# A change to a kernel

A Trainium2 kernel in raw Bass. Each change is traced through the code before it is run; then its result is given, and at the end why.

## The kernel

This version passes the check below. Parts that the changes do not touch are left out, as marked.

~~~python
from contextlib import ExitStack
import concourse.bass as bass
from concourse import mybir
F32 = mybir.dt.float32
I32 = mybir.dt.int32
ALU = mybir.AluOpType
ACT = mybir.ActivationFunctionType
AX = mybir.AxisListType
P = 128
BANK = 512
LN_EPS = 1e-5
class Steps:
    def __init__(self, sem):
        self.sem, self.n = sem, 0
class Chain:
    def __init__(self, eng, steps):
        self.eng, self.steps, self.sem = eng, steps, steps.sem
    @property
    def n(self):
        return self.steps.n
    def link(self, ins):
        self.steps.n += 1
# ... lines 23 to 29 left out
def moe_ffn(nc, rep, cst, mem, banks, NT, NE, F):
    D = P
# ... lines 32 to 35 left out
    XN, XNT = mem["XN"], mem["XNT"]
    xsort, ysort = mem["xsort"][rep], mem["ysort"]
    NB = 4
    HEAD = MAXT % NB + NB
    ident, before, ones, gw, gb = cst["ident"], cst["before"], cst["ones"], cst["gw"], cst["gb"]
    with ExitStack() as ctx:
        def sb(name, shape, dt=F32):
            return ctx.enter_context(nc.sbuf_tensor(f"{name}_{rep}", shape, dt))
# ... lines 44 to 61 left out
        first = sb("first", [P, NT])
# ... lines 63 to 87 left out
        G = sb("G", [P, NT, D])
# ... lines 89 to 126 left out
        with nc.Block() as block:
# ... lines 128 to 141 left out
            def _(gp):
                gp.iota(xr[:, :, D], [[P, NT]], base=0, channel_multiplier=1, allow_small_or_imprecise_dtypes=True)
                gp.wait_ge(var_ready, 1)
                gp.tensor_tensor(rstd[:], vare[:], cst["neghalf"][:, 0:1].to_broadcast([P, NT]), ALU.pow).then_inc(rstd_ready, 1)
# ... lines 146 to 157 left out
            def _(pe):
# ... lines 159 to 165 left out
                for t in range(NT):
                    if t % 4 == 0:
                        pe.wait_ge(xnT_ready, t // 4 + 1)
                    mm = pe.matmul(pR[:, t * NE:(t + 1) * NE], XNT[:, t * P:(t + 1) * P], gw[:], start=True, stop=True)
                mm.then_inc(gate_done, 1)
# ... lines 171 to 183 left out
                def up(t, s):
# ... lines 185 to 187 left out
                    for j in range(FC):
                        mm = pe.matmul(pH[s % 2][:, j * P:(j + 1) * P], w1s[:, s, j * P:(j + 1) * P],
                                       xT[:, bass.ds(t, 1), :], start=True, stop=True)
                    mm.then_inc(h_psum, 1)
                def tile_products(t, s):
# ... lines 193 to 198 left out
                    for j in range(FC):
                        mm = pe.matmul(pY[s % 2][:, 0:D], hT[:, s % 2, j, :], W2[:, bass.ds(e, 1), j, :],
                                       start=(j == 0), stop=(j == FC - 1))
                    mm.then_inc(y_psum, 1)
# ... lines 203 to 220 left out
            def _(ve):
# ... lines 222 to 228 left out
                ve.tensor_scalar(vare[:], mv[:, :, 1], LN_EPS, None, ALU.add).then_inc(var_ready, 1)
                ve.wait_ge(rstd_ready, 1)
                for t in range(NT):
                    ve.tensor_scalar(xr[:, t, 0:D], X[:, t, :], mv[:, t, 0:1], rstd[:, t:t + 1],
                                     ALU.subtract, ALU.mult).then_inc(xn_ready, 1)
                def ebc(ap):
                    return ap.unsqueeze(2).to_broadcast([P, NT, NE])
                ch.step(ve.memset(zero[:], 0.0))
                ve.wait_ge(gate_done, 1)
                ch.step(ve.tensor_tensor(lg[:], pR[:, 0:NT * NE].rearrange("p (t e) -> p t e", e=NE),
                                         gb[:].unsqueeze(1).to_broadcast([P, NT, NE]), ALU.add))
# ... lines 240 to 242 left out
                ch.step(ve.tensor_reduce(den[:], ex[:], AX.X, ALU.add))
                ch.step(ve.reciprocal(rden[:], den[:]))
                ch.step(ve.tensor_tensor(pb[:], ex[:], ebc(rden[:]), ALU.mult))
                ch.step(ve.tensor_reduce(pmax[:], pb[:], AX.X, ALU.max))
                ve.tensor_scalar(wtok[:], pmax[:], 0.5, None, ALU.mult)
                ch.step(ve.tensor_tensor(pb[:], pb[:], ebc(pmax[:]), ALU.is_ge))
                ch.step(ve.tensor_tensor(pb[:], pb[:], cst["falling"][:].unsqueeze(1).to_broadcast([P, NT, NE]), ALU.mult))
                ch.step(ve.tensor_reduce(first[:], pb[:], AX.X, ALU.max))
                ve.tensor_tensor(onehot[:], pb[:], ebc(first[:]), ALU.is_equal).then_inc(onehot_ready, 1)
# ... lines 252 to 254 left out
                ch.step(ve.tensor_tensor_scan(cum[:, 1:1 + NE * NT], tot[:].rearrange("p e t -> p (e t)"), zero[:], 0.0, ALU.add, ALU.add))
                C = cum[:, 1:1 + NE * NT].rearrange("p (e t) -> p e t", t=NT)
                ends, starts = C[:, :, NT - 1], cum[:, 0:NE * NT].rearrange("p (e t) -> p e t", t=NT)[:, :, 0]
                ch.step(ve.tensor_tensor(cnt[:], ends, starts, ALU.subtract))
                ch.step(ve.tensor_tensor(over[:], cnt[:].unsqueeze(2).to_broadcast([P, NE, NT]),
                                         cst["tilestart"][:].unsqueeze(1).to_broadcast([P, NE, NT]), ALU.is_gt))
                ch.step(ve.tensor_reduce(ntile[:], over[:], AX.X, ALU.add))
                ch.step(ve.memset(tend[:, 0:1], 0.0))
                ch.step(ve.tensor_tensor_scan(tend[:, 1:1 + NE], ntile[:], zero[:, 0:NE], 0.0, ALU.add, ALU.add))
                ch.step(ve.scalar_tensor_tensor(goff[:], tend[:, 0:NE], float(P), starts, ALU.mult, ALU.subtract))
                ch.step(ve.tensor_tensor(base[:], C, tot[:], ALU.subtract))
                ch.step(ve.tensor_tensor(base[:], base[:], goff[:].unsqueeze(2).to_broadcast([P, NE, NT]), ALU.add))
                ch.step(ve.tensor_tensor(slot[:], pRank[:, 0:NT * NE].rearrange("p (t e) -> p t e", e=NE),
                                         base[:].rearrange("p e t -> p t e"), ALU.add))
                ch.step(ve.tensor_tensor(slot[:], slot[:], onehot[:], ALU.mult))
                ch.step(ve.tensor_reduce(posf[:], slot[:], AX.X, ALU.add))
                ve.tensor_copy(pos[:], posf[:]).then_inc(pos_ready, 1)
                ch.step(ve.tensor_tensor(past[:], cst["tileno"][:].unsqueeze(2).to_broadcast([P, MAXT, NE]),
                                         tend[:, 1:1 + NE].unsqueeze(1).to_broadcast([P, MAXT, NE]), ALU.is_ge))
                ch.step(ve.tensor_reduce(eoff[:], past[:], AX.X, ALU.add))
# ... lines 275 to 284 left out
                def take_y(t, s):
                    ve.wait_ge(y_psum, t + 1)
                    ve.tensor_tensor(Y[:, bass.ds(t, 1), :], pY[s % 2][:, 0:D], b2t[:, bass.ds(t, 1), :], ALU.add).then_inc(y_ready, 1)
# ... lines 288 to 302 left out
                for t in range(NT):
                    if t % 4 == 0:
                        ve.wait_ge(gathered[t // 4], 16)
                    ve.scalar_tensor_tensor(X[:, t, :], G[:, t, :], wtok[:, t:t + 1], X[:, t, :], ALU.mult, ALU.add)
def layernorm(ve, gp, X, XN, t, ch, var_ready, rstd_ready, xn_ready, neghalf, NT):
    if ve is not None:
# ... lines 309 to 314 left out
        ve.tensor_scalar(t["vare"][:], t["mv"][:, :, 1], LN_EPS, None, ALU.add).then_inc(var_ready, 1)
        ve.wait_ge(rstd_ready, 1)
        for n in range(NT):
            ve.tensor_scalar(XN[:, n, :], X[:, n, :], t["mv"][:, n, 0:1], t["rstd"][:, n:n + 1],
                             ALU.subtract, ALU.mult).then_inc(xn_ready, 1)
    if gp is not None:
        gp.wait_ge(var_ready, 1)
        gp.tensor_tensor(t["rstd"][:], t["vare"][:], neghalf[:, 0:1].to_broadcast([P, NT]), ALU.pow)\
          .then_inc(rstd_ready, 1)
def attn_project(nc, cst, mem, banks, B, L, NH):
    NT, NG, TB = B * L // P, B * L // BANK, 4
    DK = P // NH
    X, XN, XNT = mem["X"], mem["XN"], mem["XNT"]
    QT, KT, KBT, K, KB, V, VB, VP = (mem[n] for n in ("QT", "KT", "KBT", "K", "KB", "V", "VB", "VP"))
    ident = cst["ident"]
    TAPS, PAD = cst["convw"].shape[2], VP.shape[2] - L
    with ExitStack() as ctx:
        def sb(name, shape, dt=F32):
            return ctx.enter_context(nc.sbuf_tensor(f"a_{name}", shape, dt))
# ... lines 334 to 336 left out
        PRE = [sb(f"PRE{w}", [P, B, TAPS - 1 + L]) for w in range(3)]
        CV = [sb(f"CV{w}", [P, B, L]) for w in range(3)]
# ... lines 339 to 359 left out
        raw_src = [QT[:], KT[:], None]
        ring = banks[2:6]
        with nc.Block() as block:
            @block.tensor
            def _(pe):
# ... lines 365 to 380 left out
                for t in range(NT):
                    mm = pe.matmul(banks[7][:, t * NH:(t + 1) * NH], XNT[:, t * P:(t + 1) * P], cst["wb"][:], start=True, stop=True)
                mm.then_inc(beta_psum, 1)
                pe.wait_ge(proj_taken, 3 * NG)
                for w in range(3):
                    for g in range(NG):
                        i = w * NG + g
                        pe.wait_ge(silu_ready, w * B + g * BANK // L + 1)
                        if i >= 4:
                            pe.wait_ge(raw_taken, i - 3)
                        for t in range(TB):
                            n = g * TB + t
                            if w < 2:
                                src = raw_src[w][:, n * P:(n + 1) * P]
                            else:
                                b, o = n * P // L, n * P % L
                                src = VP[:, b, PAD + o:PAD + o + P]
                            tr = pe.transpose(ring[i % 4][:, t * P:(t + 1) * P], src, ident[:])
                        tr.then_inc(raw_psum, 1)
                pe.wait_ge(raw_taken, 3 * NG)
                for w, src in enumerate((Q, K, KB)):
                    pe.wait_ge(norm_ready, w + 1)
                    for g in range(NG):
# ... lines 404 to 406 left out
                        for t in range(TB):
                            tr = pe.transpose(ring[i % 4][:, t * P:(t + 1) * P], src[:, g * TB + t, :], ident[:])
                        tr.then_inc(nT_psum, 1)
            @block.scalar
            def _(act):
# ... lines 412 to 414 left out
                for w in range(3):
                    for c in range(NG):
                        i = w * NG + c
                        act.wait_ge(proj_psum, i + 1)
                        b, o = c * BANK // L, c * BANK % L
# ... lines 420 to 422 left out
                for w, dst in enumerate((QT[:].rearrange("p (b l) -> p b l", b=B), KT[:].rearrange("p (b l) -> p b l", b=B), VP[:, :, PAD:PAD + L])):
                    for b in range(B):
                        act.wait_ge(conv_ready, w * B + b + 1)
                        act.activation(dst[:, b, :], CV[w][:, b, :], ACT.Silu).then_inc(silu_ready, 1)
# ... lines 427 to 436 left out
                act.wait_ge(ss_ready, 2)
                act.activation(rn[:], ss[:], ACT.Sqrt).then_inc(rn_ready, 1)
                for w, dst in enumerate((QT, KT, KBT)):
                    for g in range(NG):
                        act.wait_ge(nT_psum, w * NG + g + 1)
                        act.activation(dst[:, g * BANK:(g + 1) * BANK], ring[(w * NG + g) % 4][:], ACT.Copy).then_inc(nT_taken, 1)
            @block.gpsimd
            def _(gp):
                layernorm(None, gp, X, XN, ln, None, var_ready, rstd_ready, xn_ready, cst["neghalf"], NT)
                gp.wait_ge(beta_ready, 1)
                gp.wait_ge(raw_taken, 3 * NG)
                gp.tensor_tensor(VB[:].rearrange("p t (h d) -> p (t h) d", h=NH), V[:].rearrange("p t (h d) -> p (t h) d", h=NH),
                                 beta[:].rearrange("p t h -> p (t h)").unsqueeze(2).to_broadcast([P, NT * NH, DK]), ALU.mult).then_inc(vb_ready, 1)
            @block.vector
            def _(ve):
                ch = Chain(ve, cst["dve_steps"])
                for w in range(3):
                    ve.memset(PRE[w][:, :, 0:TAPS - 1], 0.0)
                ve.memset(VP[:, :, 0:PAD], 0.0)
                layernorm(ve, None, X, XN, ln, ch, var_ready, rstd_ready, xn_ready, None, NT)
                for w in range(3):
                    ve.wait_ge(proj_taken, (w + 1) * NG)
                    for k in range(TAPS):
                        for b in range(B):
                            src, cw = PRE[w][:, b, k:k + L], cst["convw"][:, w, k:k + 1]
                            if k == 0:
                                ins = ve.tensor_scalar(CV[w][:, b, :], src, cw, None, ALU.mult)
                            else:
                                ve.wait_ge(ch.sem, ch.n - B + 1)
                                ins = ve.scalar_tensor_tensor(CV[w][:, b, :], src, cw, CV[w][:, b, :], ALU.mult, ALU.add)
                            if k == TAPS - 1:
                                ins.then_inc(conv_ready, 1)
                            else:
                                ch.link(ins)
                        if k == TAPS - 2:
                            ch.wait()
                ve.wait_ge(beta_exp, 1)
                ch.step(ve.tensor_scalar(eb[:], eb[:], 1.0, None, ALU.add))
                ve.reciprocal(beta[:], eb[:]).then_inc(beta_ready, 1)
                for w in range(2):
                    ve.wait_ge(sq_ready, NG * (w + 1))
                    ch.step(ve.tensor_reduce(ss[:, w, :, :], SQ[w][:].rearrange("p t (h d) -> p t h d", h=NH), AX.X, ALU.add))
                    ve.tensor_scalar(ss[:, w, :, :], ss[:, w, :, :], 1e-6, None, ALU.add).then_inc(ss_ready, 1)
                ve.wait_ge(rn_ready, 1)
                ch.step(ve.reciprocal(rn[:], rn[:]))
                ve.wait_ge(raw_taken, 2 * NG)
                ve.wait_ge(beta_ready, 1)
                def bc(ap):
                    return ap.rearrange("p t h -> p (t h)").unsqueeze(2).to_broadcast([P, NT * NH, DK])
                def heads(ap):
                    return ap.rearrange("p t (h d) -> p (t h) d", h=NH)
                ve.tensor_tensor(heads(Q[:]), heads(Q[:]), bc(rn[:, 0, :, :]), ALU.mult).then_inc(norm_ready, 1)
                ve.tensor_tensor(heads(K[:]), heads(K[:]), bc(rn[:, 1, :, :]), ALU.mult).then_inc(norm_ready, 1)
                ve.wait_ge(norm_ready, 2)
                ve.tensor_tensor(heads(KB[:]), heads(K[:]), bc(beta[:]), ALU.mult).then_inc(norm_ready, 1)
def attn_delta(nc, cst, mem, banks, B, L, NH):
    C = 32
    NT, TB, DK = B * L // P, 4, P // NH
    CT = P // C
    TH = NT // B
    NG = NT // TB
    QT, KT, KBT, K, KB, VB, VP = (mem[n] for n in ("QT", "KT", "KBT", "K", "KB", "VB", "VP"))
    FS, FL, DEL = (mem[n] for n in ("FS", "FL", "DEL"))
    PAD = VP.shape[2] - L
# ... lines 501 to 507 stand in the diff
        def sem(name):
            return ctx.enter_context(nc.semaphore(f"d_{name}"))
        ATP = sb("ATP", [P, NG, BANK])
        TP = sb("TP", [P, NG, BANK])
        TMP = sb("TMP", [P, 2, BANK])
        TT = sb("TT", [P, 2, BANK])
        BD = sb("BD", [P, 4, TB * NH, P])
        WT = sb("WT", [P, NT * P])
        UT = sb("UT", [P, 2, BANK])
        U = sb("U", [P, NT, P])
        SB = sb("SB", [P, B, P])
        FLP = mem["XN"][:].rearrange("p (b t) c -> p b (t c)", b=B)
        TAP = sb("TAP", [P, L])
        bd_zero, sb_zero = sem("bd_zero"), sem("sb_zero")
        at_psum, at_ready = sem("at_psum"), sem("at_ready")
        t_ready = sem("t_ready")
        bd_ready = sem("bd_ready")
        tt_psum, tt_ready = sem("tt_psum"), sem("tt_ready")
        z_psum, z_ready = sem("z_psum"), sem("z_ready")
        tz_psum = sem("tz_psum")
        wt_psum, wt_ready = sem("wt_psum"), sem("wt_ready")
        ut_psum, ut_ready = sem("ut_psum"), sem("ut_ready")
        u0_psum, u0_ready = sem("u0_psum"), sem("u0_ready")
        m_psum, m_ready = sem("m_psum"), sem("m_ready")
        ws_psum = sem("ws_psum")
        u_ready = sem("u_ready")
        s_psum, s_ready = sem("s_psum"), sem("s_ready")
        o_psum, o_taken = sem("o_psum"), sem("o_taken")
# ... lines 536 to 541 stand in the diff
            return blocks(ap).unsqueeze(2).to_broadcast([P, TB * NH, CT, C])
        def product(pe, bank, lhs, slot):
            for t in range(TB):
                for a in range(NH):
                    mm = pe.matmul(bank[a * C:(a + 1) * C, t * P:(t + 1) * P], lhs(t, a), BD[:, slot, t * NH + a, :], start=True, stop=True)
            return mm
        def o_bank(b, t):
            return banks[4 + 2 * b + t % 2]
        with nc.Block() as block:
            @block.tensor
            def _(pe):
                for g in range(NG):
                    if g >= 2:
                        pe.wait_ge(at_ready, g - 1)
                    for t in range(TB):
                        for c in range(CT):
                            for h in range(NH):
                                rows, cols = slice(h * DK, (h + 1) * DK), slice((g * TB + t) * P + c * C, (g * TB + t) * P + (c + 1) * C)
                                mm = pe.matmul(banks[6 + g % 2][h * C:(h + 1) * C, t * P + c * C:t * P + (c + 1) * C],
                                               KT[rows, cols], KBT[rows, cols], start=True, stop=True)
                    mm.then_inc(at_psum, 1)
                def transposes(i):
                    pe.wait_ge(t_ready, i + 1)
                    if i >= 2:
                        pe.wait_ge(*((tt_ready, i - 1) if i - 2 < STEPS else (bd_ready, i - 1)))
                    for t in range(TB):
                        tr = pe.transpose(banks[2 + i % 2][:, t * P:(t + 1) * P], TP[:, i % NG, t * P:(t + 1) * P], cst["ident"][:])
                    tr.then_inc(tt_psum, 1)
                def second(i):
                    pe.wait_ge(z_ready, i + 1)
                    pe.wait_ge(tt_ready, i + 1)
                    if i >= 2:
                        pe.wait_ge(t_ready, NG + i - 1)
                    product(pe, banks[4 + i % 2], lambda t, a: TT[:, i % 2, t * P + a * C:t * P + (a + 1) * C], 2 + i % 2).then_inc(tz_psum, 1)
                for i in range(STEPS):
                    transposes(i)
                    pe.wait_ge(bd_ready, i + 1)
                    if i < NG:
                        pe.wait_ge(at_ready, i + 1)
                    if i >= 2:
                        pe.wait_ge(z_ready, i - 1)
                    product(pe, banks[i % 2], lambda t, a: ATP[:, i % NG, t * P + a * C:t * P + (a + 1) * C], i % 2).then_inc(z_psum, 1)
                    if i > 0:
                        second(i - 1)
                second(STEPS - 1)
                def u0(g):
                    pe.wait_ge(ut_ready, g + 1)
# ... lines 589 to 597 stand in the diff
                        pe.wait_ge(ut_ready, g)
                    if g >= 2:
                        pe.wait_ge(u0_ready, g - 1)
                    product(pe, banks[6], lambda t, a: VB[:, g * TB + t, a * DK:(a + 1) * DK], g % 2).then_inc(ut_psum, 1)
                    product(pe, banks[7], lambda t, a: KB[:, g * TB + t, a * DK:(a + 1) * DK], g % 2).then_inc(wt_psum, 1)
                    if g > 0:
# ... lines 604 to 624 stand in the diff
                    rows = slice(c * C, (c + 1) * C)
                    for b in range(B):
                        cols = slice((b * TH + t) * P + c * C, (b * TH + t) * P + (c + 1) * C)
                        i = n * B + b
                        if n > 0:
                            pe.wait_ge(s_ready, i - B + 1)
                        pe.matmul(banks[b][rows, 0:P], WT[:, cols], SB[:, b, :], start=True, stop=True).then_inc(ws_psum, 1)
                        if c == 0 and t >= 2:
                            pe.wait_ge(o_taken, (t - 2) * B + b + 1)
                        pe.matmul(o_bank(b, t)[rows, 0:P], QT[:, cols], SB[:, b, :], start=True, stop=True)
                        if t > 0:
                            mm = intra(b, t - 1, c)
                            if c == CT - 1:
                                mm.then_inc(o_psum, 1)
                    for b in range(B):
                        tile, i = b * TH + t, n * B + b
                        pe.wait_ge(u_ready, i + 1)
                        pe.matmul(banks[2 + b][:, 0:P], K[rows, tile, :], U[rows, tile, :], start=(n == 0),
                                  stop=(n == L // C - 1), skip_group_check=True).then_inc(s_psum, 1)
                for b in range(B):
                    for h in range(NH):
                        mm = intra(b, TH - 1, h)
                    mm.then_inc(o_psum, 1)
            @block.scalar
            def _(act):
                for g in range(NG):
                    act.wait_ge(at_psum, g + 1)
                    act.activation(ATP[:, g, :], banks[6 + g % 2][:], ACT.Copy, scale=-1.0).then_inc(at_ready, 1)
                act.wait_ge(bd_zero, 1)
                for i in range(STEPS):
                    act.wait_ge(t_ready, i + 1)
                    if i >= 2:
                        act.wait_ge(z_psum, i - 1)
                    for a in range(NH):
                        cp = act.activation(spread_dst(i % 2, a), blocks(TP[a * C:(a + 1) * C, i % NG, :]), ACT.Copy)
                    cp.then_inc(bd_ready, 1)
                    act.wait_ge(tt_psum, i + 1)
                    if i >= 2:
                        act.wait_ge(tz_psum, i - 1)
                    act.activation(TT[:, i % 2, :], banks[2 + i % 2][:], ACT.Copy).then_inc(tt_ready, 1)
                for g in range(NG):
                    i = STEPS + g
                    act.wait_ge(tt_psum, i + 1)
                    if g < 2:
                        act.wait_ge(z_psum, i - 1)
                    else:
                        act.wait_ge(wt_psum, g - 1)
                    for a in range(CT):
                        cp = act.activation(spread_dst(g % 2, a), blocks(banks[2 + i % 2][a * C:(a + 1) * C, :]), ACT.Copy)
                    cp.then_inc(bd_ready, 1)
                    act.wait_ge(wt_psum, g + 1)
                    act.activation(WT[:, g * BANK:(g + 1) * BANK], banks[7][:], ACT.Copy).then_inc(wt_ready, 1)
                for t in range(TH):
                    for b in range(B):
                        act.wait_ge(o_psum, t * B + b + 1)
                        act.activation(DEL[:, b * TH + t, :], o_bank(b, t)[:, 0:P], ACT.Copy).then_inc(o_taken, 1)
            @block.gpsimd
            def _(gp):
                gp.memset(BD[:, 0:2, :, :].rearrange("p s m c -> p (s m c)"), 0.0).then_inc(bd_zero, 1)
                gp.memset(SB[:], 0.0).then_inc(sb_zero, 1)
                f = cst["firl"]
                n = 0
                for k in range(POOL_TAPS):
                    for b in range(B):
                        lag = KL - 1 - k
                        src, coef = VP[:, b, PAD - lag:PAD - lag + L], f[:, k:k + 1].to_broadcast([P, L])
                        if n > 0:
                            gp.wait_ge(pool_fir, n)
                        gp.tensor_tensor(FLP[:, b, :] if k == 0 else TAP[:], src, coef, ALU.mult).then_inc(pool_fir, 1)
                        n += 1
                        if k > 0:
                            gp.wait_ge(pool_fir, n)
                            gp.tensor_tensor(FLP[:, b, :], FLP[:, b, :], TAP[:], ALU.add).then_inc(pool_fir, 1)
                            n += 1
# ... lines 699 to 717 stand in the diff
                for g in range(NG):
                    ve.wait_ge(at_ready, g + 1)
                    tmp = TMP[:, g % 2, :]
                    if g >= 2:
                        ve.wait_ge(t_ready, g - 1)
                    ch.step(ve.tensor_tensor(blocks(tmp), blocks(ATP[:, g, :]), stacked(cst["t2mask"][:]), ALU.mult))
                    ch.step(ve.tensor_tensor(blocks(tmp), blocks(tmp), stacked(cst["istack"][:]), ALU.add))
                    ve.transpose(TP[:, g, :], tmp).then_inc(t_ready, 1)
                def add(i):
                    ve.wait_ge(tz_psum, i + 1)
                    ve.wait_ge(t_ready, i + 1)
                    ve.tensor_tensor(TP[:, i % NG, :], TP[:, i % NG, :], banks[4 + i % 2][:], ALU.add).then_inc(t_ready, 1)
                for i in range(STEPS):
                    ve.wait_ge(z_psum, i + 1)
                    if i >= 2:
                        ve.wait_ge(tz_psum, i - 1)
                    mask = cst["quarter"][:, i // NG, :].rearrange("p (a n) -> p a n", n=C).unsqueeze(1).to_broadcast([P, TB * NH, CT, C])
                    ve.tensor_tensor(BD[:, 2 + i % 2, :, :].rearrange("p s (a n) -> p s a n", n=C), all_blocks(banks[i % 2][:]), mask, ALU.mult).then_inc(z_ready, 1)
                    if i > 0:
                        add(i - 1)
                add(STEPS - 1)
# ... lines 739 to 745 stand in the diff
                    ve.tensor_copy(UT[:, g % 2, :], banks[6][:]).then_inc(ut_ready, 1)
# ... lines 747 to 757 stand in the diff
                    rows = slice(c * C, (c + 1) * C)
                    for b in range(B):
                        tile, i = b * TH + t, n * B + b
                        ve.wait_ge(ws_psum, i + 1)
                        ve.tensor_tensor(U[rows, tile, :], U[rows, tile, :], banks[b][rows, 0:P], ALU.subtract).then_inc(u_ready, 1)
                    for b in range(B):
# ... lines 764 to 773 stand in the diff
    NT, NG, TB, DK = B * L // P, B * L // BANK, 4, P // NH
    NB, NP = 4, NH // 2
    X, XNT, V, VP, FS, FL, DEL = (mem[n] for n in ("X", "XNT", "V", "VP", "FS", "FL", "DEL"))
    PAD = VP.shape[2] - L
    R = 2 * NB * NH
    ident = cst["ident"]
    with ExitStack() as ctx:
        def sb(name, shape, dt=F32):
            return ctx.enter_context(nc.sbuf_tensor(f"m_{name}", shape, dt))
        def sem(name):
            return ctx.enter_context(nc.semaphore(f"m_{name}"))
        FSt, FLt = sb("FSt", [P, NT, P]), sb("FLt", [P, NT, P])
        DELT = sb("DELT", [P, NT * P])
        SQ = sb("SQ", [P, 2, NB, TB, P])
        SQM = sb("SQM", [P, TB, P])
        ms = sb("ms", [P, NT, NB, NH])
        ST = sb("ST", [P, NT, 2, NB, NH])
        STT = sb("STT", [R, NT * P])
        G = sb("G", [P, 2, NP, BANK])
        lg = sb("lg", [P, NT, NH, NB])
        mx = sb("mx", [P, NT, NH])
        ex = sb("ex", [P, NT, NH, NB])
        MIX = sb("MIX", [P, NT, P])
        TMP = sb("TMP", [P, TB, P])
        PM = sb("PM", [P, 2, TB, P])
        PT = sb("PT", [P, TB, P])
        os_ = sb("os", [P, NT, NH])
        ro = sb("ro", [P, NT, NH])
        OT = sb("OT", [P, 2, BANK])
        pool_step = sem("pool_step")
        tr_psum, tr_taken = sem("tr_psum"), sem("tr_taken")
        sq_ready, sq_read = sem("sq_ready"), sem("sq_read")
        ms_ready, rms_ready = sem("ms_ready"), sem("rms_ready")
        st_psum, st_taken = sem("st_psum"), sem("st_taken")
        gate_psum, gelu_ready = sem("gate_psum"), sem("gelu_ready")
        logit_psum, logit_read = sem("logit_psum"), sem("logit_read")
        shifted, exp_done = sem("shifted"), sem("exp_done")
        weights_ready, pool_mix = sem("weights_ready"), sem("pool_mix")
        mix_ready, mixsq_ready, os_ready, ro_ready = sem("mix_ready"), sem("mixsq_ready"), sem("os_ready"), sem("ro_ready")
        o_ready = sem("o_ready")
        oT_psum, oT_taken = sem("oT_psum"), sem("oT_taken")
        out_psum, x_added = sem("out_psum"), sem("x_added")
        tok = [FSt, FLt, DEL, V]
        def by_chan(br, c):
            b, o = c * BANK // L, c * BANK % L
            if br == 2:
                return DELT[:, c * BANK:(c + 1) * BANK]
            if br == 3:
                return VP[:, b, PAD + o:PAD + o + BANK]
            return (FS, FL)[br][:, b, o:o + BANK]
        def tiles(c):
            return slice(c * TB, (c + 1) * TB)
        with nc.Block() as block:
            @block.tensor
            def _(pe):
                def branches(c):
                    for br in range(3):
                        i = c * 3 + br
                        if i >= 2:
                            pe.wait_ge(tr_taken, i - 1)
                        for t in range(TB):
                            n = c * TB + t
                            src = DEL[:, n, :] if br == 2 else (FS, FL)[br][:, n * P // L, n * P % L:n * P % L + P]
                            tr = pe.transpose(banks[i % 2][:, t * P:(t + 1) * P], src, ident[:])
# ... lines 838 to 845 left out
                def gate(c):
                    cols = slice(c * BANK, (c + 1) * BANK)
                    pe.wait_ge(tr_taken, 3 * c + 3)
                    for hp in range(NP):
# ... lines 850 to 857 left out
                        pe.matmul(bank[:], cst["w1x"][:], XNT[:, cols], start=True, stop=False)
# ... lines 859 to 861 left out
                        pe.matmul(bank[:], cst["wst"][:, hp, :], STT[:, cols], start=False, stop=True).then_inc(gate_psum, 1)
                def logits(c):
# ... lines 864 to 866 left out
                    for t in range(TB):
                        for hp in range(NP):
                            o = t * NH * NB + hp * 2 * NB
                            mm = pe.matmul(banks[3][:, o:o + 2 * NB], G[:, c % 2, hp, t * P:(t + 1) * P], cst["w2bd"][:], start=True, stop=True)
                    mm.then_inc(logit_psum, 1)
                def output(c):
# ... lines 873 to 882 left out
                    for t in range(TB):
                        mm = pe.matmul(banks[0][:, t * P:(t + 1) * P], OT[:, c % 2, t * P:(t + 1) * P], cst["wo"][:], start=True, stop=True)
                    mm.then_inc(out_psum, 1)
# ... lines 886 to 896 left out
            def _(act):
                dst = [FSt[:].rearrange("p t c -> p (t c)"), FLt[:].rearrange("p t c -> p (t c)"), DELT[:]]
                def branches(c):
                    for k, br in enumerate((2, 3, 0, 1)):
                        if br < 2:
                            i = c * 3 + br
                            act.wait_ge(tr_psum, i + 1)
                            act.activation(dst[br][:, c * BANK:(c + 1) * BANK], banks[i % 2][:], ACT.Copy).then_inc(tr_taken, 1)
# ... lines 905 to 910 left out
                    act.activation(dst[2][:, c * BANK:(c + 1) * BANK], banks[i % 2][:], ACT.Copy).then_inc(tr_taken, 1)
# ... lines 912 to 915 left out
                def rows(c):
# ... lines 917 to 941 left out
                rows(0)
# ... lines 943 to 947 left out
                rows(1)
                gelu(0)
                rows(2)
# ... lines 951 to 953 left out
                rows(3)
# ... lines 955 to 968 left out
            def weight(c, br):
                return ex[:, tiles(c), :, :].rearrange("p t h b -> p (t h) b")[:, :, br:br + 1].to_broadcast([P, TB * NH, DK])
            @block.gpsimd
            def _(gp):
                ch = Chain(gp, Steps(pool_step))
                for c in range(NG):
# ... lines 975 to 978 left out
                    gp.tensor_tensor(h3(pm), h3(DEL[:, tiles(c), :]), weight(c, 2), ALU.mult)
                    ch.step(gp.tensor_tensor(h3(PT[:]), h3(V[:, tiles(c), :]), weight(c, 3), ALU.mult))
                    gp.tensor_tensor(pm, pm, PT[:], ALU.add).then_inc(pool_mix, 1)
                    gp.wait_ge(pool_mix, c + 1)
                    gp.wait_ge(os_ready, c + 1)
                    gp.tensor_tensor(ro[:, tiles(c), :], os_[:, tiles(c), :],
                                     cst["neghalf"][:, 0:1].to_broadcast([P, TB * NH]).rearrange("p (t h) -> p t h", t=TB), ALU.pow).then_inc(ro_ready, 1)
            @block.vector
            def _(ve):
                ch = Chain(ve, cst["dve_steps"])
                def stats(c):
                    for k, br in enumerate((2, 3, 0, 1)):
# ... lines 991 to 994 left out
                        ve.tensor_reduce(ms[:, tiles(c), br, :], SQ[:, c % 2, k, :, :].rearrange("p t (h d) -> p t h d", h=NH), AX.X, ALU.add).then_inc(sq_read, 1)
                    ve.wait_ge(sq_read, (c + 1) * NB)
                    m = ms[:, tiles(c), :, :].rearrange("p t b h -> p (t b h)")
                    ve.tensor_scalar(m, m, 1.0 / DK, 1e-8, ALU.mult, ALU.max).then_inc(ms_ready, 1)
                flat = [P, TB * NH, NB]
                def by_row(ap):
                    return ap.unsqueeze(2).to_broadcast(flat)
                def logits(c):
# ... lines 1003 to 1005 left out
                    ve.tensor_tensor(l, banks[3][:, 0:TB * NH * NB].rearrange("p (r b) -> p r b", b=NB),
                                     cst["gb2"][:].unsqueeze(1).to_broadcast(flat), ALU.add).then_inc(logit_read, 1)
                    ve.wait_ge(logit_read, c + 1)
                    ch.step(ve.tensor_tensor(lg[:, tiles(c), :, :], lg[:, tiles(c), :, :],
                                             cst["rtemp"][:].unsqueeze(1).unsqueeze(3).to_broadcast([P, TB, NH, NB]), ALU.mult))
                    ch.step(ve.tensor_reduce(m, l, AX.X, ALU.max))
                    ve.tensor_tensor(l, l, by_row(m), ALU.subtract).then_inc(shifted, 1)
                def mix(c):
# ... lines 1014 to 1016 left out
                    ch.step(ve.tensor_reduce(m, e, AX.X, ALU.add))
                    ch.step(ve.reciprocal(m, m))
                    ch.step(ve.tensor_tensor(e, e, by_row(m), ALU.mult))
                    fl = ex[:, tiles(c), :, :].rearrange("p t h b -> p t (h b)")
                    ch.step(ve.tensor_tensor(fl, fl, cst["floor"][:].rearrange("p h b -> p (h b)").unsqueeze(1).to_broadcast([P, TB, NH * NB]), ALU.max))
                    ch.step(ve.tensor_reduce(m, e, AX.X, ALU.add))
                    ch.step(ve.reciprocal(m, m))
                    ve.tensor_tensor(e, e, by_row(m), ALU.mult).then_inc(weights_ready, 1)
                    ve.wait_ge(weights_ready, c + 1)
                    M = MIX[:, tiles(c), :]
                    ve.tensor_tensor(h3(M), h3(FSt[:, tiles(c), :]), weight(c, 0), ALU.mult)
                    ch.step(ve.tensor_tensor(h3(TMP[:]), h3(FLt[:, tiles(c), :]), weight(c, 1), ALU.mult))
                    ch.step(ve.tensor_tensor(M, M, TMP[:], ALU.add))
                    ve.wait_ge(pool_mix, c + 1)
                    ve.tensor_tensor(M, M, PM[:, c % 2, :, :], ALU.add).then_inc(mix_ready, 1)
                def mean_square(c):
                    ve.wait_ge(mixsq_ready, c + 1)
                    o = os_[:, tiles(c), :].rearrange("p t h -> p (t h)")
                    ch.step(ve.tensor_reduce(o, h3(SQM[:]), AX.X, ALU.add))
                    ve.tensor_scalar(o, o, 1.0 / DK, 1e-5, ALU.mult, ALU.add).then_inc(os_ready, 1)
                def normalise(c):
                    ve.wait_ge(ro_ready, c + 1)
                    ve.wait_ge(mix_ready, c + 1)
                    M = MIX[:, tiles(c), :]
                    ve.tensor_tensor(h3(M), h3(M), ro[:, tiles(c), :].rearrange("p t h -> p (t h)").unsqueeze(2).to_broadcast([P, TB * NH, DK]), ALU.mult).then_inc(o_ready, 1)
                def add_x(c):
                    ve.wait_ge(out_psum, c + 1)
                    ve.tensor_tensor(X[:, tiles(c), :], X[:, tiles(c), :], banks[0][:].rearrange("p (t c) -> p t c", c=P), ALU.add).then_inc(x_added, 1)
# ... lines 1045 to 1059 left out
def attn_consts(nc, cst, a, banks, NH, pad_zero):
    C, DK, NB, NP = 32, P // NH, 4, NH // 2
    HID = P
    U_ = a["L0_attn_gW1"].shape[1]
    with ExitStack() as ctx:
        def sb(name, shape, dt=F32):
            return ctx.enter_context(nc.sbuf_tensor(f"c_{name}", shape, dt))
# ... lines 1067 to 1075 left out
        with nc.Block() as block:
            @block.sync
            def _(sp):
                def ld(dst, src):
                    sp.dma_start(dst, src).then_inc(loaded, 16)
# ... lines 1081 to 1095 left out
                for h in range(NH):
                    ld(onrep[h * DK:(h + 1) * DK, :], a["L0_attn_onorm_w"].rearrange("(d o) -> d o", o=1))
# ... lines 1098 to 1100 left out
                stat = gw1[HID:HID + 3 * NB * DK, :].rearrange("(b k d) u -> k d b u", b=NB, k=3)
                for h in range(NH):
                    rows, cols = slice(h * DK, (h + 1) * DK), slice(h % 2 * U_, (h % 2 + 1) * U_)
                    for k, dst in enumerate((wm, wr, wx)):
                        ld(dst[rows, :, h // 2, cols], stat[k])
                    ld(wbr[rows, :, h // 2, cols], gw1[HID + 3 * NB * DK:, :].rearrange("(b d) u -> d b u", b=NB))
                sp.wait_ge(pad_zero, 32)
            @block.gpsimd
            def _(gp):
                n = [0]
                def sel_(dst, src, op, base, pattern, cm, last=False):
                    gp.wait_ge(step, n[0])
                    gp.affine_select(out=dst, in_=src, compare_op=op, fill=0.0, base=base, pattern=pattern,
# ... lines 1114 to 1130 left out
                sel_(v, v, ALU.is_ge, 0, [[0, 64], [-DK, NH]], 1)
                sel_(v, v, ALU.is_ge, DK - 1, [[0, 64], [DK, NH]], -1)
# ... lines 1133 to 1135 left out
                sel_(cst["mmask"][:], cst["blk"][:], ALU.is_ge, 0, [[1, P]], -1)
# ... lines 1137 to 1146 left out
            def _(ve):
# ... lines 1148 to 1152 left out
                for i, dst in enumerate((cst["t2mask"], cst["istack"])):
                    ve.tensor_reduce(dst[:], full[:, i, :].rearrange("p (b c) -> p c b", c=C), AX.X, ALU.add)
# ... lines 1155 to 1158 left out
                ve.tensor_scalar(cst["wo"][:], cst["wo"][:], onrep[:, 0:1], None, ALU.mult)
                ve.wait_ge(ps, 1)
                for i in range(2):
                    w = wbr[:].rearrange("p b n u -> p (b n u)")[:, i * BANK:(i + 1) * BANK]
                    ve.scalar_tensor_tensor(w, banks[i][:], 1.0 / DK, w, ALU.mult, ALU.add)
                ve.tensor_copy(cst["wst"][:].rearrange("p n u -> p (n u)"), banks[2][0:8 * NH, 0:NP * P])
            @block.tensor
            def _(pe):
# ... lines 1167 to 1170 left out
                for i in range(8):
                    w = (wr, wx)[i // NB]
                    mm = pe.matmul(banks[2][0:8 * NH, 0:NP * P], sel[:, i, :, :].rearrange("p b h -> p (b h)"),
                                   w[:, i % NB, :, :].rearrange("p n u -> p (n u)"), start=(i == 0), stop=(i == 7))
                mm.then_inc(ps, 1)
def program(nc, a):
    x, out = a["L0_attn_x"], a["out"]
    B, L, D = x.shape
    NT = B * L // P
    NE, _, F = a["L0_ffn_w1"].shape
    FC = F // P
    MAXT = NT + NE - 1
    NH = a["L0_attn_Wb"].shape[1]
    with ExitStack() as ctx:
        def sb(name, shape, dt=F32):
            return ctx.enter_context(nc.sbuf_tensor(name, shape, dt))
        def sem(name):
            return ctx.enter_context(nc.semaphore(name))
        banks = [ctx.enter_context(nc.psum_tensor(f"bank{i}", [P, BANK], F32)) for i in range(8)]
        X = sb("X", [P, NT, D])
        XN = sb("XN", [P, NT, D])
        XNT = sb("XNT", [P, NT * P])
        b1rows = sb("b1rows", [NE * FC, P])
        b1T = sb("b1T", [P, NE, FC])
        cst = {
# ... lines 1196 to 1199 left out
            "blk": sb("blk", [P, P]), "mmask": sb("mmask", [P, P]),
            "quarter": sb("quarter", [P, 4, P]), "t2mask": sb("t2mask", [P, 32]), "istack": sb("istack", [P, 32]),
            "wqkv": sb("wqkv", [P, 3, P]), "convw": sb("convw", [P, 3, 4]), "wb": sb("wb", [P, NH]),
            "firs": sb("firs", [P, a["L0_attn_fir_s"].shape[2]]), "firl": sb("firl", [P, a["L0_attn_fir_l"].shape[2]]),
# ... lines 1204 to 1252 left out
        with ExitStack() as attn:
            PAD = a["L0_attn_fir_l"].shape[2] - 1
            def ab(name, shape):
                mem[name] = attn.enter_context(nc.sbuf_tensor(name, shape, F32))
            ab("VP", [P, B, PAD + L])
            for name in ("FS", "FL"):
                ab(name, [P, B, L])
            for name in ("V", "DEL"):
                ab(name, [P, NT, P])
            with ExitStack() as delta:
                def db(name, shape):
                    mem[name] = delta.enter_context(nc.sbuf_tensor(name, shape, F32))
                for name in ("QT", "KT", "KBT"):
# ... lines 1266 to 1268 left out
                attn_project(nc, cst, mem, banks, B, L, NH)
                attn_delta(nc, cst, mem, banks, B, L, NH)
            attn_mix(nc, cst, mem, banks, B, L, NH)
# ... lines 1272 to 1281 left out
def kernel(**inputs):
# ... lines 1283 to 1287 left out
    for name in _INS:
        v = np.ascontiguousarray(inputs[name])
        arrays["in_" + name] = v
        aps[name] = nc.dram_tensor("in_" + name, v.shape, mybir.dt.from_np(v.dtype), kind="ExternalInput").ap()
    aps["out"] = nc.dram_tensor("out_0", inputs['L0_attn_x'].shape, F32, kind="ExternalOutput").ap()
# ... lines 1293 to 1295 left out
~~~

## The check

Each version is built for the chip and then run in the instruction-level simulator with its race detector on. The run must end, and the outputs must be finite and agree with the reference within bounds. A version can fail by a data race, a semaphore race, a deadlock, NaN or inf, wrong values, a read of memory that it has not written, or a refusal by the build. The simulator fills memory that was never written with NaN and refuses most reads of bytes that still belong to an earlier tile.

## Change 1, to the kernel above

~~~diff
--- before.py
+++ after.py
@@ -501,7 +501,7 @@
     NL = 4
     STEPS = NL * NG
     KL = cst["firl"].shape[1]
-    POOL_TAPS = 16
+    POOL_TAPS = 22
     with ExitStack() as ctx:
         def sb(name, shape, dt=F32):
             return ctx.enter_context(nc.sbuf_tensor(f"d_{name}", shape, dt))
@@ -536,6 +536,7 @@
         fir_step, pool_fir = sem("fir_step"), sem("pool_fir")
         def spread_dst(slot, a):
             return BD[a * C:(a + 1) * C, slot, :, a * C:(a + 1) * C]
+        M = [BD[:, 2, :, :], BD[:, 3, :, :]] + [m[:].rearrange("p g (s c) -> p (g s) c", c=P) for m in (ATP, TP)]
         def blocks(ap):
             return ap.rearrange("p (s n) -> p s n", n=C)
         def all_blocks(ap):
@@ -589,9 +590,23 @@
                     for t in range(TB):
                         tr = pe.transpose(banks[g % 2][:, t * P:(t + 1) * P], UT[:, g % 2, t * P:(t + 1) * P], cst["ident"][:])
                     tr.then_inc(u0_psum, 1)
+                def scores(g):
+                    for h in range(NH):
+                        n = g * NH + h
+                        rows = slice(h * DK, (h + 1) * DK)
+                        if n >= 2:
+                            pe.wait_ge(m_ready, n - 1)
+                        for t in range(TB):
+                            cols = slice((g * TB + t) * P, (g * TB + t + 1) * P)
+                            mm = pe.matmul(banks[4 + n % 2][:, t * P:(t + 1) * P], KT[rows, cols], QT[rows, cols], start=True, stop=True)
+                        mm.then_inc(m_psum, 1)
+                transposes(STEPS)
+                pe.wait_ge(t_ready, NG + STEPS)
                 for g in range(NG):
                     i = STEPS + g
-                    transposes(i)
+                    scores(g)
+                    if g + 1 < NG:
+                        transposes(i + 1)
                     pe.wait_ge(bd_ready, i + 1)
                     if g >= 1:
                         pe.wait_ge(wt_ready, g)
@@ -604,21 +619,12 @@
                         u0(g - 1)
                 u0(NG - 1)
                 pe.wait_ge(u0_ready, NG)
-                for g in range(NG):
-                    for h in range(NH):
-                        rows = slice(h * DK, (h + 1) * DK)
-                        if g >= 1:
-                            pe.wait_ge(m_ready, (g - 1) * NH + h + 1)
-                        for t in range(TB):
-                            cols = slice((g * TB + t) * P, (g * TB + t + 1) * P)
-                            mm = pe.matmul(banks[h][:, t * P:(t + 1) * P], KT[rows, cols], QT[rows, cols], start=True, stop=True)
-                        mm.then_inc(m_psum, 1)
                 pe.wait_ge(m_ready, NG * NH)
                 pe.wait_ge(wt_ready, NG)
                 pe.wait_ge(sb_zero, 1)
                 def intra(b, t, h):
                     tile = b * TH + t
-                    return pe.matmul(o_bank(b, t)[:, h * DK:(h + 1) * DK], BD[:, tile // TB, tile % TB * NH + h, :],
+                    return pe.matmul(o_bank(b, t)[:, h * DK:(h + 1) * DK], M[tile // TB][:, tile % TB * NH + h, :],
                                      U[:, tile, h * DK:(h + 1) * DK], start=False, stop=True, skip_group_check=True)
                 for n in range(L // C):
                     c, t = n % CT, n // CT
@@ -699,19 +705,21 @@
             @block.vector
             def _(ve):
                 ch = Chain(ve, cst["dve_steps"])
+                H = L // 2
+                pieces = [(b, slice(o, o + H)) for b in range(B) for o in (0, H)]
                 taps = [(FS, cst["firs"], 0, k) for k in range(cst["firs"].shape[1])] + \
                        [(FL, cst["firl"], POOL_TAPS, k) for k in range(POOL_TAPS, KL)]
+                steps = [(tap, piece) for tap in taps for piece in pieces]
                 done = [0]
                 def fir(count):
-                    for dst, f, first, k in taps[done[0]:done[0] + count]:
-                        for b in range(B):
-                            lag = f.shape[1] - 1 - k
-                            src = VP[:, b, PAD - lag:PAD - lag + L]
-                            if k == first:
-                                ve.tensor_scalar(dst[:, b, :], src, f[:, k:k + 1], None, ALU.mult).then_inc(fir_step, 1)
-                            else:
-                                ve.wait_ge(fir_step, B * done[0] + b - B + 1)
-                                ve.scalar_tensor_tensor(dst[:, b, :], src, f[:, k:k + 1], dst[:, b, :], ALU.mult, ALU.add).then_inc(fir_step, 1)
+                    for (dst, f, first, k), (b, part) in steps[done[0]:done[0] + count]:
+                        start = PAD - (f.shape[1] - 1 - k) + part.start
+                        src = VP[:, b, start:start + H]
+                        if k == first:
+                            ve.tensor_scalar(dst[:, b, part], src, f[:, k:k + 1], None, ALU.mult).then_inc(fir_step, 1)
+                        else:
+                            ve.wait_ge(fir_step, done[0] - len(pieces) + 1)
+                            ve.scalar_tensor_tensor(dst[:, b, part], src, f[:, k:k + 1], dst[:, b, part], ALU.mult, ALU.add).then_inc(fir_step, 1)
                         done[0] += 1
                 def stacked(ap):
                     return ap.unsqueeze(1).to_broadcast([P, TB * CT, C])
@@ -739,7 +747,18 @@
                 def take_u0(g):
                     ve.wait_ge(u0_psum, g + 1)
                     ve.tensor_copy(U[:, g * TB:(g + 1) * TB, :], banks[g % 2][:].rearrange("p (t c) -> p t c", c=P)).then_inc(u0_ready, 1)
+                def mask_scores(g):
+                    if g == NG - 1:
+                        ve.wait_ge(tt_psum, STEPS + NG)
+                    for h in range(NH):
+                        n = g * NH + h
+                        ve.wait_ge(m_psum, n + 1)
+                        ve.tensor_tensor(M[g].rearrange("p (t h) c -> p t h c", h=NH)[:, :, h, :], banks[4 + n % 2][:].rearrange("p (t c) -> p t c", c=P),
+                                         cst["mmask"][:].unsqueeze(1).to_broadcast([P, TB, P]), ALU.mult).then_inc(m_ready, 1)
+                        fir(1)
+                ve.wait_ge(tz_psum, STEPS)
                 for g in range(NG):
+                    mask_scores(g)
                     ve.wait_ge(ut_psum, g + 1)
                     if g >= 2:
                         ve.wait_ge(u0_psum, g - 1)
@@ -747,11 +766,6 @@
                     if g > 0:
                         take_u0(g - 1)
                 take_u0(NG - 1)
-                for g in range(NG):
-                    for h in range(NH):
-                        ve.wait_ge(m_psum, g * NH + h + 1)
-                        ve.tensor_tensor(BD[:, g, :, :].rearrange("p (t h) c -> p t h c", h=NH)[:, :, h, :], banks[h][:].rearrange("p (t c) -> p t c", c=P),
-                                         cst["mmask"][:].unsqueeze(1).to_broadcast([P, TB, P]), ALU.mult).then_inc(m_ready, 1)
                 ve.wait_ge(u0_ready, NG)
                 for n in range(L // C):
                     c, t = n % CT, n // CT
@@ -764,10 +778,9 @@
                         i = n * B + b
                         ve.wait_ge(s_psum, i + 1)
                         ve.tensor_tensor(SB[:, b, :], banks[2 + b][:, 0:P], cst["blk"][:], ALU.mult).then_inc(s_ready, 1)
-                    if n % 2 == 1:
-                        fir(1)
-                fir(len(taps) - done[0])
-                ve.wait_ge(fir_step, B * len(taps))
+                    fir(1)
+                fir(len(steps) - done[0])
+                ve.wait_ge(fir_step, len(steps))
                 ve.wait_ge(pool_fir, B * (2 * POOL_TAPS - 1))
                 ve.tensor_tensor(FL[:], FL[:], FLP, ALU.add)
 def attn_mix(nc, cst, mem, banks, B, L, NH):
~~~

### Trace

1. Diff, hunk by hunk.
 - `POOL_TAPS` goes from 16 to 22.
 - A list `M` names four score stores: BD slots 2 and 3, then ATP and TP viewed as [P, 16, 128].
 - PE: `scores(g)` is added in banks 4 and 5 with `m_psum`/`m_ready`. `transposes` moves one step ahead, and a wait on `t_ready` of `NG + STEPS` is added.
 - PE: the old score loop in `banks[h]` is removed with its `m_ready` wait. `intra` reads `M`.
 - DVE: `fir` is cut into half-length pieces, with `fir_step` counted per piece.
 - DVE: `mask_scores` is added inside the g loop with waits on `tz_psum` and `tt_psum`. The old mask loop goes.
 - DVE: `fir(1)` runs every n, and the closing counts change.

2. Sizes. `attn_mix` calls `rows(3)` last, so NG = 4. `o_bank` gives banks 4 to 7 for B = 2. Then L = 1024, NT = 16, TH = 8 and STEPS = 16. `product` fills 128 partitions with NH blocks of 32, so NH = 4, DK = 32 and TB*NH = 16. BD[:, 2, :, :] is [P, 16, 128]. ATP is [P, 4, 512], and its view merges g with s (contiguous) into [P, 16, 128]. The shapes agree, and no SBUF is added.

3. M[0] and M[1]: does a product still read BD slots 2 and 3? Their reader is `second(i)` with slot `2 + i % 2`, and the last is i = 15, giving `tz_psum` 16. DVE runs `ve.wait_ge(tz_psum, STEPS)` before the first mask. Later products use `g % 2`, slots 0 and 1, and ACT's `spread_dst` writes only those. The slots are free, and each mask writes whole 128-column blocks, so no old value is left in them.

4. M[2], ATP: its last PE reader is the z product of i = 15. DVE waited for `z_psum` 16 in its i loop. ACT's ATP writes were awaited through `at_ready` in DVE's first loop, whose own reads precede the add chain. Mask g = 2 is ordered after all of them.

5. M[3], TP: PE still reads TP in `transposes(16)` to `transposes(19)`. Before g = 3 DVE runs `ve.wait_ge(tt_psum, STEPS + NG)`, which is 20, and the 20th increment comes from `transposes(19)`. ACT's reads of TP end with `bd_ready` 16, which PE awaited before the z product of i = 15, and DVE has seen that product. DVE's own `add` writes were followed by PE reads that DVE now awaits. Ordered.

6. Can that wait of 20 lock up? PE issues `transposes(16)`, then in g = 0 `scores(0)` and `transposes(17)`; in g = 1 `transposes(18)`; in g = 2 `scores(2)` and `transposes(19)`. The last needs `t_ready` 20 and `bd_ready` 18. ACT supplies 18 in its g = 1 pass, after `tt_psum` 18 and `z_psum` 16. None of these needs mask 3, so it is reachable.

7. The rest of the cycle. g = 0: n = 2 waits `m_ready` 1, supplied by the mask of n = 0, which waits only `m_psum` 1. PE then needs `bd_ready` 17, from ACT after `tt_psum` 17. DVE waits `ut_psum` 1 and copies UT. g = 1: n = 4 waits `m_ready` 3, already met. DVE ends with `take_u0(0)`, and PE issues `u0(0)` after products that need `ut_ready` 1 and `wt_ready` 1. g = 2: n = 10 waits `m_ready` 9, and DVE reaches that mask after `take_u0(0)`. g = 3: n = 14 waits 13, and DVE holds `tt_psum` 20 by then. `u0(3)` follows product 3, and `take_u0(3)` follows it. No cycle.

8. PSUM banks 2 and 3 with early transposes. i = 16 uses bank 2, whose tenant 14 is released by `tt_ready` 15. i = 17 waits `tt_ready` 16 for bank 3. i = 18 waits `bd_ready` 17 and i = 19 waits 18, each being ACT's copy of tenant i - 2. Correct on all four trips.

9. Banks 4 and 5. Before `scores`, DVE's `add(14)` and `add(15)` read them. `pe.wait_ge(t_ready, NG + STEPS)` is 4 + 16 = 20, the last add. Within scores, n waits `m_ready` n - 1, so the mask of n - 2 in the same bank is finished. Two unordered TensorE writes from different row tiles of one tiling mode in one bank and quadrant raise a collision according to the Trainium skill's PSUM page, and n and n + 2 have different `rows`. The `m_ready` wait, following the complete read of n, keeps them apart; all four matmuls of one n share a row tile. Neighbouring n use different banks.

10. The waits lost with the old loop. It used banks 0 to 3 before `ws` and `s` took them. Banks 0 and 1 now last held `u0`, released by `pe.wait_ge(u0_ready, NG)`. Banks 2 and 3 last held transposes, released by `bd_ready` up to 20 before the products. `m_ready` of `NG * NH` = 16 remains ahead of `intra` and `o_bank`, so banks 4 and 5 and all of `M` are settled. Bank 6 is covered through `ut_ready`, bank 7 by `wt_ready` 4.

11. `u0` reuses bank g % 2: `u0(2)` needs `u0_ready` 1, awaited at g = 3 as 2; `u0(3)` needs 2, the same wait. The moved code leaves this intact.

12. Accumulation: are bits or values from scores harmful in `o_bank`? The QT matmul has `start=True` for each 32-row quadrant, clearing the bank's bits there, and by t = 1 all four quadrants have started before `intra` on tile 0 adds with `start=False`. Score values are overwritten in columns 0 to 127, the only ones read.

13. `fir`: four pieces, tap-major. Step 4 waits `4 - 4 + 1` = 1, that is step 0, same piece and previous tap. Step 17 waits 14, which is step 13. The increments all come from DVE, a strict FIFO. At the FL change `k == first` writes without a wait to a fresh buffer. The slice start PAD - lag + 0 or 512, length 512, tiles the old range. Calls: 16 in the masks and 32 in the n loop; an exhausted slice does nothing, and the closing call takes the remainder. `fir_step` ends at `len(steps)`.

14. Pool taps: count is 2 + 21 * 4 = 86, and the wait is 2 * 43 = 86. FL starts at tap 22, pool at 0 to 21. Does firl have more than 22 taps? Its shape comes from the inputs, and no printed line gives it. Nothing printed shows it shorter, so no failure follows.

15. Operands: the mask reads PSUM and SBUF with one PSUM tensor input, fp32, partitions from 0; the output is SBUF. `scores` takes K = 32 rows at 0, 32, 64 or 96 for both operands and writes 512 columns in all. Legal.

16. Weighing: no fault was found. The riskiest access is the mask writing TP at g = 3 while transposes still run, closed by `ve.wait_ge(tt_psum, STEPS + NG)`. What stays open is the unseen firl length. The forecast is a pass.

Verdict before the run: it passes the check (chance of passing: 90 in 100).

### Result

The version passed the check.

## Why change 1 passed

A near version failed with a data race:

~~~text
PsumBankConflict: PSUM bank conflict (core 0): PE WRITE(bank0) and the earlier DVE READ(bank0) both use PSUM bank 0, partitions 0-31, and nothing orders them: the earlier instruction is DVE instruction #381 and engine PE is only synchronized with DVE instructions through #380.
Prior Instruction I-4798 : DVE TensorCopy wait:S[d_u0_psum]>=3 out=[dt.float32@d_U_set+1024:[[2048, 128], [1, 512]]] in=[dt.float32@bank0_set:[[512, 128], [1, 512]]]  update:S[d_u0_ready]++1
[cut]
~~~

From that version to this one:

~~~diff
--- before.py
+++ after.py
@@ -619,4 +619,5 @@
                         u0(g - 1)
                 u0(NG - 1)
+                pe.wait_ge(u0_ready, NG)
                 pe.wait_ge(m_ready, NG * NH)
                 pe.wait_ge(wt_ready, NG)
@@ -755,4 +756,5 @@
                         ve.tensor_tensor(M[g].rearrange("p (t h) c -> p t h c", h=NH)[:, :, h, :], banks[4 + n % 2][:].rearrange("p (t c) -> p t c", c=P),
                                          cst["mmask"][:].unsqueeze(1).to_broadcast([P, TB, P]), ALU.mult).then_inc(m_ready, 1)
+                        fir(1)
                 ve.wait_ge(tz_psum, STEPS)
                 for g in range(NG):
@@ -764,5 +766,4 @@
                     if g > 0:
                         take_u0(g - 1)
-                    fir(4)
                 take_u0(NG - 1)
                 ve.wait_ge(u0_ready, NG)
~~~

The easiest place to break was banks 0 and 1 at the start of the recurrence. The first `pe.matmul(banks[b][rows, 0:P], WT[:, cols], SB[:, b, :], ...)` overwrites what `take_u0` reads on DVE. The rule, from the message and the Trainium skill's PSUM page, is that two engines on one bank and quadrant need an ordering.

In the old kernel the masks came after every `take_u0`, so `pe.wait_ge(m_ready, NG * NH)` also covered those reads. Now the last mask stands before the UT copy of the last g, before `take_u0(2)` and `take_u0(3)`, so `m_ready` 16 no longer implies either read. Only `pe.wait_ge(u0_ready, NG)` does.

The near version lacks that line. Its message names a PE write and DVE #381, a TensorCopy waiting `d_u0_psum` >= 3 and writing U at +1024. That is 8 * 128, so tile 8 and `take_u0(2)`, reading bank 0. "Only synchronized ... through #380" fits the UT copy of g = 3, likely the one seen by PE through `ut_ready` 4 in `u0(3)`. The message does not print the PE instruction; it is likely the first bank 0 product of the recurrence. The added wait for 4 orders both copies.

On a chip. No chip run of this version is shown, and a pass in the simulator leaves that open.

The trace in hindsight. The forecast was right. Step 10 decided it: "Banks 0 and 1 now last held `u0`, released by `pe.wait_ge(u0_ready, NG)`", the line that the near version lacks. Step 16 ranked the TP mask as riskiest instead; its closing line `ve.wait_ge(tt_psum, STEPS + NG)` holds at 20, and no run tests its absence. Recounted: `t_ready` 4 + 16 = 20, `bd_ready` 18 for `transposes(19)`, `m_ready` 16, `pool_fir` 2 + 84 = 86. Step 2 inferred its shapes partly beside left-out lines; the message's U stride of 2048 confirms NT = 16. Step 14 left the length of firl open: with 22 taps or fewer DVE would never write FL before the last add, so the pass shows more than 22.

To carry over. When work is moved ahead of a PSUM bank's last reader, check whether the semaphore of that work still implies the read is done before the bank is rewritten; if not, something else that orders the read before the rewrite must stand there, such as a wait on the reader's own semaphore.
